# A change to a kernel

A Trainium2 kernel in raw Bass. Each change is traced through the code before it is run; then its result is given, and at the end why.

## The kernel

This version passes the check below. Parts that the changes do not touch are left out, as marked.

~~~python
from contextlib import ExitStack
import concourse.bass as bass
from concourse import mybir
F32 = mybir.dt.float32
F32R = mybir.dt.float32r
BF16 = mybir.dt.bfloat16
ALU = mybir.AluOpType
ACT = mybir.ActivationFunctionType
AXX = mybir.AxisListType.X
P = 128
T = 1024
D = 512
NT = T // P
KC = D // P
HALF = T // 2
NKV, G, DH = 8, 4, 16
# ... lines 17 to 29 left out
HT_W, ACT_W, WR_W = 0, 8192, 8192 + 22528
# ... lines 31 to 35 left out
HT_B = SB0
ACT_B = SB0 + 4 * ACT_W
WR_B = SB0 + 4 * WR_W
class Order:
    def __init__(self):
        self.n = 0
        self.at = {}
    def add(self, name):
        assert name not in self.at, name
        self.at[name] = (self.n, 0)
# ... lines 46 to 50 left out
    def before(self, name, turn=0):
        base, per = self.at[name]
        return base + turn * per if per else base
class Banks:
    def __init__(self):
        self.count = [0] * 8
        self.at = {}
        self.next = 0
    def add(self, name, bank=None):
        assert name not in self.at, name
# ... lines 61 to 63 left out
        self.at[name] = (bank, self.count[bank], 0)
        self.count[bank] += 1
    def loop(self, names, turns):
        start = list(self.count)
        mine = []
        for name in names:
            self.add(name)
            mine.append((name, *self.at[name][:2]))
# ... lines 72 to 76 left out
    def get(self, name, turn=0):
        b, c, per = self.at[name]
        return b, (c + turn * per if per else c)
# ... lines 80 to 84 left out
MIXER_POOL = list(MIXER)
# ... lines 86 to 88 left out
MIXER_POOL.remove(("out", 1, 1))
MIXER_POOL.insert(MIXER_POOL.index(("up", 1, 0)), ("out", 1, 1))
MIXER_POOL.remove(("ln", 0, 1))
# ... lines 92 to 94 left out
def plan():
# ... lines 96 to 100 left out
    for hf in range(2):
# ... lines 102 to 106 left out
    for hf in range(2):
        banks.add(("vT", hf))
    banks.attn = list(banks.count)
    banks.add("modT")
    for hf in range(2):
# ... lines 112 to 116 left out
    for t in range(NT):
# ... lines 118 to 120 left out
    for hf in range(2):
# ... lines 122 to 128 left out
    for hf in range(2):
        for m in range(2):
            banks.add(("eo", hf, m))
    for t in range(NT):
# ... lines 133 to 136 left out
    for kind, y, hf in MIXER:
# ... lines 138 to 163 left out
    for hf in range(2):
# ... lines 165 to 177 left out
    for hf in range(2):
# ... lines 179 to 196 left out
    pieces.add("hin")
    pieces.add("fcd")
    pieces.add("hout")
    pieces.add("wup")
    for c in range(3):
        pieces.add(("w13", c))
    pieces.loop([("w13", "L", 0), ("w13", "L", 1)], HC1 // 2 - 1)
    base = pieces.at[("w13", 0)][0]
    pieces.at[("w13", "even")] = (base + 2, 2)
    pieces.at[("w13", "last")] = (base + HC1 - 1, 0)
    for k in range(W2_PIECES):
        pieces.add(("w2", k))
    prods.loop([("up", j, hf) for j in range(2) for hf in range(2)], HC0 // 2)
    for hf in range(2):
        for j in range(2):
            prods.add(("g", "F", j, hf))
    prods.loop([("g", "L", j, hf) for j in range(2) for hf in range(2)], HC1 // 2 - 1)
    for hf in range(2):
        prods.add(("g", "E", 0, hf))
    return banks, pieces, prods
SUNITS = [(i, gp, kh) for i in range(NT) for gp in range(2) for kh in range(1 if i < 4 else 2)]
NS = len(SUNITS)
AHEAD = 6
CTX_AT = AHEAD + 2
def width(s):
    i, _, kh = SUNITS[s]
    return min(P * (i + 1), 512) if kh == 0 else P * (i - 3)
def slots_before(h, s=0):
    if isinstance(h, int) and h < 2:
        return h * (NS + 2) + s
    base = h * (NS + 4) - 4
    if s == "ctx":
        return base + CTX_AT
    return base + s + (2 if s >= CTX_AT else 0)
def ctx_at(n):
    if isinstance(n, int) and n >= NKV - 2:
        return slots_before(NKV) + 2 * (n - (NKV - 2))
    return slots_before(n + 2, "ctx")
def body_steps(nxt, nxt2, ctx):
    todo = []
    if nxt:
        for s in range(AHEAD, NS):
            if s == CTX_AT and ctx:
                todo.append(("ctx", -1, None, 1400))
            todo.append(("s", 1, s, 110 + 2 * width(s)))
        todo.append(("max", 1, None, 1600))
        todo.append(("mod", 1, None, 300))
    elif ctx:
        todo.append(("ctx", -1, None, 1400))
    if nxt2:
        todo += [("s", 2, s, 110 + 2 * width(s)) for s in range(AHEAD)]
# ... lines 248 to 272 stand in the diff
        cursor = [MISC_B]
        def at(name, shape, dt, offset=None):
            if offset is None:
                offset = cursor[0]
                size = 4 if dt in (F32, F32R) else 2
                for n in shape[1:]:
                    size *= n
                cursor[0] += (size + 31) // 32 * 32
            return nc.alloc_sbuf_tensor_at(name, shape, dt, offset=offset)
        def sem(name):
            return ctx.enter_context(nc.semaphore(name))
        AR = at("arena", [P, AR_WORDS], F32R, SB0)
        def ar(word, *dims):
            n = 1
            for d in dims:
                n *= d
            v = AR[:, word:word + n]
            if len(dims) == 2:
                v = v.rearrange("p (a b) -> p a b", b=dims[1])
            if len(dims) == 3:
                v = v.rearrange("p (a b c) -> p a b c", b=dims[1], c=dims[2])
            return v
        K = 256
        hT = [ar(HT_W, KC, T), ar(HT_W + KC * T, KC, T)]
        x = at("x", [P, NT, D], F32, X_B)
        xnb = at("xnb", [P, 4, D], F32, XN_B)
        raw = at("raw", [P, 2, 1024], F32, RAW_B)
        full = at("full", [P, 2, D], F32, FULL_B)
        Qst = at("Qst", [99, NKV, G, T], BF16, ACT_B)
        Kst = at("Kst", [99, NKV, T], BF16, ACT_B + 65536)
        vtok = at("vtok", [P, NT, P], F32, ACT_B + 81920)
        wq2 = at("wq2", [P, 1024], F32, ACT_B + 81920)
        vr = at("vr", [P, NT, 32], F32, ACT_B + 81920 + 4096)
        mt = at("mt", [32, 2, P], F32, ACT_B + 81920 + 5120)
        mparts = at("mparts", [32, 3, P], BF16, ACT_B + 81920 + 6144)
        maskb = at("maskb", [P, 2, P], BF16, ACT_B + 81920 + 7168)
        Wqkv = [ar(WR_W, KC, 768), ar(WR_W + 3072, KC, 768)]
        cosb = at("cosb", [P, T], F32, WR_B + 24 * 1024)
        sinb = at("sinb", [P, T], F32, WR_B + 28 * 1024)
        rsw = at("rsw", [P, 2, HALF], F32, WR_B + 32 * 1024)
        rq = [at(f"rq{k}", [P, HALF], F32, WR_B + b * 1024) for k, b in enumerate((36, 38, 46))]
        parts = [at(f"parts{k}", [P, 3, HALF], BF16, b)
# ... lines 315 to 326 stand in the diff
        u = [ar(ACT_W, HC0, T), ar(ACT_W + 32 * K, HC0, T)]
        lat = [ar(ACT_W + 64 * K, 2, T), ar(ACT_W + 72 * K, 2, T)]
        gg = at("gg", [P, D], F32, ACT_B + 80 * 1024)
        bb = at("bb", [P, D], F32, ACT_B + 82 * 1024)
        Wex = [ar(ACT_W + 84 * K, 2, LAT), ar(ACT_W + 86 * K, 2, LAT)]
        yb = at("yb", [P, 2, D], F32, ACT_B + 84 * 1024)
        gb0 = at("gb0", [P, D], F32, ACT_B + 40 * 1024)
        gb0t = at("gb0t", [P, D], F32, ACT_B + 42 * 1024)
        Wg = [ar(ACT_W + 60 * K, KC, NE), ar(ACT_W + 60 * K + 32, KC, NE)]
        lg = at("lg", [NE, T], F32, ACT_B + 56 * 1024)
# ... lines 337 to 343 stand in the diff
        xs = at("xs", [P, 2, T], F32, ACT_B + 12 * 1024)
        xsr = [ar(ACT_W + 20 * K, 2, T), ar(ACT_W + 28 * K, 2, T)]
        sz = at("sz", [P, 2, T], F32, ACT_B + 36 * 1024)
        yzr = [ar(ACT_W + 44 * K, 2, T), ar(ACT_W + 52 * K, 2, T)]
        sq = at("sq", [P, 2, T], F32, ACT_B + 60 * 1024)
        hob = [ar(ACT_W + 68 * K, T), ar(ACT_W + 72 * K, T)]
        hof = at("hof", [P, T], F32, ACT_B + 76 * 1024)
        yz = at("yz", [P, 2, T], F32, ACT_B + 80 * 1024)
        dg = at("dg", [P, 4, P], F32, WR_B + 8 * 1024)
        rb = at("rb", [P, HALF], F32, WR_B + 10 * 1024)
        Wdn = [ar(WR_W + 40 * K, KC, P), ar(WR_W + 42 * K, KC, P)]
        Whi = [ar(WR_W + 44 * K, 4, P), ar(WR_W + 46 * K, 4, P)]
        Wfd = [ar(WR_W, 2, 2, P), ar(WR_W + 2 * K, 2, 2, P)]
        Who = [ar(WR_W + 4 * K, 2, P), ar(WR_W + 5 * K, 2, P)]
        Wuo = [ar(WR_W + 12 * K, D), ar(WR_W + 14 * K, D)]
        rt = at("rt", [P, NT, D], F32, WR_B + 16 * 1024)
        Abc = at("Abc", [P, D], F32, WR_B + 32 * 1024)
        Bbc = at("Bbc", [P, D], F32, WR_B + 34 * 1024)
        t36 = at("t36", [P, D], F32, WR_B + 36 * 1024)
        t38 = at("t38", [P, D], F32, WR_B + 38 * 1024)
        gT = [ar(ACT_W, HC1, T), ar(ACT_W + 44 * K, HC1, T)]
        W13 = [[ar(WR_W + 16 * K * 0 + (8 * s) * K, 2, KC, P), ar(WR_W + (8 * s + 4) * K, 2, KC, P)] for s in range(2)]
        w2_at = [WR_W + (16 + 4 * k) * K for k in range(4)] + [WR_W + 4 * k * K for k in range(4)]
        w2_at += [HT_W + 4 * k * K for k in range(HC1 - 8)]
        W2 = [[ar(w, D), ar(w + 2 * K, D)] for w in w2_at]
        Ast = at("Ast", [LROWS, 2432], BF16, WR_B + 36 * 1024)
        Bst = at("Bst", [LROWS, 3328], BF16, WR_B + 36 * 1024 + 4864)
        gb1 = at("gb1", [P, D], F32, WR_B + 34 * 1024)
        gb1t = at("gb1t", [P, D], F32, WR_B + 32 * 1024)
        ident = at("ident", [P, P], F32)
        identb = at("identb", [P, P], BF16)
        sc32 = at("sc32", [P, KC, 2, 16], F32)
        cols = at("cols", [P, 18], F32)
        modc = at("modc", [P, 40], F32)
        mod0c = at("mod0c", [P, 8], F32)
        st = at("st", [P, 4, 6], F32)
        mv = at("mv", [P, 2, 4, 2], F32)
        ve = at("ve", [P, 4], F32)
        rs = at("rs", [P, 2, 4], F32)
        mh = at("mh", [P, 4], F32)
        hms = at("hms", [P, 4], F32)
        hrs = at("hrs", [P, 4], F32)
        yst = at("yst", [P, 2, 6], F32)
        ymv = at("ymv", [P, 2, 2], F32)
        yve = at("yve", [P, 2, 1], F32)
        yrs = at("yrs", [P, 2, 1], F32)
        sce = at("sce", [P, 9], F32)
        alf = at("alf", [P, 2], F32)
        mxp = at("mxp", [P, 2, G, NT], F32)
        nm = at("nm", [P, G * NT], F32)
        rec = at("rec", [P, 2, G, 4], F32)
        top = at("top", [P, NT, 8], F32)
        s2 = at("s2", [P, NT], F32)
        ones = at("ones", [P, P], F32)
        assert cursor[0] <= 229344, cursor[0]
        C_C, C_G, C_BD, C_CW, C_CB, C_D, C_NW = 0, 8, 9, 10, 12, 14, 16
        ps = ctx.enter_context(nc.psum_tensor("ps", [P, 8, 512], F32))
        qscr = nc.dram_tensor("q_parts", (3, DH, NKV, G, T), BF16, kind="Internal").ap()
        kscr = nc.dram_tensor("k_parts", (3, DH, NKV, T), BF16, kind="Internal").ap()
# ... lines 403 to 426 left out
        t_full, exp_done, pv_done = sem("scoresT_ready"), sem("exp_done"), sem("pv_done")
# ... lines 428 to 449 left out
        def filled(eng, job, turn=0):
            b, n = banks.get(job, turn)
            eng.wait_ge(full_b[b], n + 1)
            return b
        def evacuated(eng, job, turn=0):
            b, n = banks.get(job, turn)
            eng.wait_ge(read_b[b], n + 1)
        def bank_of(eng, job, turn=0):
            b, n = banks.get(job, turn)
            if not (isinstance(n, int) and n == 0):
# ... lines 460 to 474 left out
        class Chain:
# ... lines 476 to 491 left out
            def leave(self, turns):
                assert self.n - self.at == self.per, (self.n - self.at, self.per)
# ... lines 494 to 497 left out
        assert sum(n for _, n in Q_ROWS) == sum(K_ROWS) == 6
        block = ctx.enter_context(nc.Block())
        @block.sync
        def _(sp):
            def load_piece(name, src, cols_, turn=0):
                n = pieces.before(name, turn)
                s = piece_slot(name)
                if not (isinstance(n, int) and n < 2):
# ... lines 506 to 511 left out
            sp.dma_start(ident[:, :], a["ident"]).then_inc(ident_in, 16)
# ... lines 513 to 533 left out
            for k, (n0, n1) in enumerate(((0, 2), (2, NKV))):
# ... lines 535 to 540 left out
            b, n = banks.get(("qkv", 1, 5))
# ... lines 542 to 558 left out
            with sp.Fori(0, NKV - 3) as k:
                head_dmas(k + 2, True)
            head_dmas(NKV - 1, False)
            sp.wait_ge(modrow_out, 32 * NKV)
# ... lines 563 to 578 left out
            sp.wait_ge(s_read, ctx_at(NKV - 1) + 2)
# ... lines 580 to 589 left out
            filled(sp, ("routed", NT - 1))
# ... lines 591 to 614 left out
            sp.wait_ge(r_ready, NT)
# ... lines 616 to 622 left out
            for t in range(NT):
                evacuated(sp, ("down", t // 4, t % 4))
                sp.dma_start(out[t * P:(t + 1) * P, :], x[:, t, :]).then_inc(out_done, 16)
            sp.wait_ge(out_done, 16 * NT)
        @block.tensor
        def _(pe):
            def mm(outp, lhs, rhs, start, stop):
                return nc.tensor.matmul(outp, lhs, rhs, start=start, stop=stop, skip_group_check=True)
            def mm3(outp, lhs, rhs, start, stop):
                mm(outp, lhs[0], rhs[0], start, False)
                mm(outp, lhs[0], rhs[1], False, False)
                return mm(outp, lhs[1], rhs[0], False, stop)
            def hilo(pair, f):
                return f(pair[0]), f(pair[1])
            def ln_turn(L, hf):
                pe.wait_ge(ln_xn, 8 * L + 4 * hf + 4)
                for c in range(KC):
                    b = bank_of(pe, ("ln", L, hf, c))
                    for t in range(4):
                        last = nc.tensor.transpose(ps[:, b, t * P:(t + 1) * P], xnb[:, t, c * P:(c + 1) * P],
                                                   ident[:, :])
                    last.then_inc(full_b[b], 1)
            tok = [slice(0, HALF), slice(HALF, T)]
            def tl(t):
                return slice(t * P, (t + 1) * P)
# ... lines 648 to 650 left out
            for kc in range(KC):
                for q in range(4):
                    last = mm(ps[32 * q:32 * q + 32, b, 0:256], sc32[:, kc, :, :].rearrange("p l m -> p (l m)"), wm0[:, kc, 256 * q:256 * q + 256],
# ... lines 654 to 658 left out
            for k in range(2):
                last = nc.tensor.transpose(ps[:, b, k * P:(k + 1) * P], full[:, 0, k * P:(k + 1) * P], ident[:, :])
            last.then_inc(full_b[b], 1)
            ln_turn(0, 0)
            for hf in range(2):
                ln_split(pe, 0, hf)
                for m in range(6):
                    if hf == 0 and m == 0:
                        weights(pe, ("wqkv", 1))
                        pe.wait_ge(wq2_done, 1)
                    b = bank_of(pe, ("qkv", hf, m))
                    for kc in range(KC):
                        last = mm3(ps[:, b, :], hilo(Wqkv, lambda w: w[:, kc, m * P:(m + 1) * P]),
                                   hilo(hT, lambda h: h[:, kc, tok[hf]]), kc == 0, kc == KC - 1)
                    last.then_inc(full_b[b], 1)
                    if (hf, m) == (0, 0):
                        ln_turn(0, 1)
            for hf in range(2):
                evacuated(pe, ("qkv", hf, 5))
                b = bank_of(pe, ("vT", hf))
                for t in range(4):
                    last = nc.tensor.transpose(ps[:, b, tl(t)], full[:, hf, tl(t)], ident[:, :])
                last.then_inc(full_b[b], 1)
            def s_unit(h, s):
                slot = s % 2
                i, gp, kh = SUNITS[s]
                w = width(s)
                before = slots_before(h, s)
                if not isinstance(before, int) or before >= 2:
                    pe.wait_ge(s_read, before - 1)
                diag = kh == (0 if i < 4 else 1)
                for e in range(2):
                    o = ps[:, 2 * slot + e, :]
                    last = mm(o[:, 0:w], Qst[0:KROWS, bass.ds(h, 1), 2 * gp + e, i * P:(i + 1) * P]
                              .rearrange("p n t -> p (n t)"),
                              Kst[0:KROWS, bass.ds(h, 1), 512 * kh:512 * kh + w].rearrange("p n t -> p (n t)"),
                              True, not diag)
                    if diag:
                        last = mm(o[:, w - P:w], identb[:, :], maskb[:, 0, :], False, True)
                last.then_inc(s_full, 1)
            def max_turn(h):
                pe.wait_ge(s_read, slots_before(h, NS) - 1)
                pe.wait_ge(nm_ready, h + 1)
                nc.tensor.transpose(ps[0:32, 0, 0:P], nm[:, :], ident[:, :]).then_inc(s_full, 1)
            def mod_step(h):
                pe.wait_ge(s_read, slots_before(h, NS + 1) - 1)
                pe.wait_ge(wmr_in, 16 * h + 16)
                w = MODW // 4
                for kc in range(KC):
                    for q in range(4):
                        last = mm(ps[32 * q:32 * q + 32, 2, 0:w], sc32[:, kc, :, :].rearrange("p l m -> p (l m)"),
                                  wmr[:, kc, w * q:w * q + w], kc == 0, kc == KC - 1)
                last.then_inc(s_full, 1)
            def t_unit(n, k):
# ... lines 713 to 719 stand in the diff
                          Qst[:, bass.ds(n, 1), :, i * P:(i + 1) * P].rearrange("p n g t -> p (n g) t"),
                          True, i > j)
# ... lines 722 to 736 stand in the diff
                    pe.wait_ge(o_copied, 2 * n + b + 1)
                    for g in range(G):
                        last = nc.tensor.transpose(ps[:, 2 * b, tl(g)], ot[:, b, tl(g)], ident[:, :])
# ... lines 740 to 749 stand in the diff
                        elif what == "max":
                            max_turn(n + d)
                        elif what == "mod":
# ... lines 753 to 760 stand in the diff
            pe.wait_ge(k_ones, 3)
            pe.wait_ge(stack_in[0], 16 * 6)
            for s in range(NS):
                s_unit(0, s)
            max_turn(0)
            mod_step(0)
            for s in range(AHEAD):
                s_unit(1, s)
            pe.wait_ge(stack_in[1], 16 * 6)
            head_body(0, True, True, False)
            with pe.Fori(0, NKV - 3) as k:
# ... lines 772 to 777 stand in the diff
            b = bank_of(pe, "modT")
            nc.tensor.transpose(ps[:, b, 0:40], full[0:40, 1, 0:P], ident[0:40, 0:40]).then_inc(full_b[b], 1)
            for hf in range(2):
# ... lines 781 to 787 stand in the diff
                if t % 4 == 0:
                    for c in range(KC):
                        evacuated(pe, ("aT", t // 4, c))
                b = bank_of(pe, ("wo", t))
                for kc in range(KC):
                    last = mm3(ps[:, b, :], hilo(aTr, lambda h: h[:, kc, tl(t)]), hilo(Wo, lambda w: w[:, kc, :]),
                               kc == 0, kc == KC - 1)
                last.then_inc(full_b[b], 1)
                if t == 5:
                    ln_turn(1, 0)
            for hf in range(2):
                ln_split(pe, 1, hf)
                weights(pe, "gate")
                b = bank_of(pe, ("gate", hf))
                for kc in range(KC):
                    last = mm3(ps[0:NE, b, :], hilo(Wg, lambda w: w[:, kc, :]), hilo(hT, lambda h: h[:, kc, tok[hf]]),
                               kc == 0, kc == KC - 1)
                last.then_inc(full_b[b], 1)
                for m in range(2):
                    b = bank_of(pe, ("fc1", hf, m))
                    for kc in range(KC):
                        last = mm3(ps[:, b, :], hilo(Wf1, lambda w: w[:, m, kc, :]),
                                   hilo(hT, lambda h: h[:, kc, tok[hf]]), kc == 0, kc == KC - 1)
                    last.then_inc(full_b[b], 1)
                if hf == 0:
                    ln_turn(1, 1)
            evacuated(pe, ("gate", 0))
            evacuated(pe, ("gate", 1))
            b = bank_of(pe, "gateT")
            for t in range(NT):
                last = nc.tensor.transpose(ps[:, b, NE * t:NE * t + NE], lg[:, tl(t)], ident[0:NE, 0:NE])
            last.then_inc(full_b[b], 1)
            with pe.Fori(0, HC0 // 2) as i:
                for j in range(2):
                    weights(pe, ("up", j), i)
                    for hf in range(2):
                        b = bank_of(pe, ("up", j, hf), i)
                        for kc in range(KC):
                            last = mm3(ps[:, b, :], hilo(Wup[j], lambda w: w[:, kc, :]),
                                       hilo(hT, lambda h: h[:, kc, tok[hf]]), kc == 0, kc == KC - 1)
                        last.then_inc(full_b[b], 1)
            weights(pe, "expert")
            for hf in range(2):
                for m in range(2):
                    evacuated(pe, ("fc1", hf, m))
                for m in range(2):
                    b = bank_of(pe, ("eo", hf, m))
                    for kc in range(2):
                        last = mm3(ps[:, b, :], hilo(Wex, lambda w: w[:, kc, m * P:(m + 1) * P]),
                                   hilo(lat, lambda h: h[:, kc, tok[hf]]), kc == 0, kc == 1)
                    last.then_inc(full_b[b], 1)
            pe.wait_ge(pr_lo, 2 * HC0)
            for t in range(NT):
# ... lines 841 to 843 left out
                for kc in range(HC0):
                    last = mm3(ps[:, b, :], hilo(u, lambda h: h[:, kc, tl(t)]), hilo(Wd0, lambda w: w[:, kc, :]),
# ... lines 846 to 853 left out
                for kc in range(2):
                    last = mm3(ps[:, b, :], hilo(eo, lambda h: h[:, kc, tl(t)]), hilo(Wf2, lambda w: w[:, kc, :]),
# ... lines 856 to 859 left out
            def lora(name, c, turn=0):
                for which, (kind, o) in enumerate((("lora", 0), ("lora3", HC1 * P))):
                    b = bank_of(pe, (kind, *name), turn)
                    for kc in range(KC):
                        last = mm(ps[:, b, kc * P:(kc + 1) * P],
# ... lines 865 to 867 left out
            for kind, y, hf in MIXER:
# ... lines 869 to 896 left out
                elif kind == "out":
                    pe.wait_ge(sq_ready, 4 * y + 2 * hf + 2)
                    b = bank_of(pe, ("ssq", y, hf))
                    for t in range(4):
                        for kc in range(2):
                            last = mm(ps[:, b, t:t + 1], sq[:, kc, tl(4 * hf + t)], ones[:, 0:1], kc == 0, kc == 1)
# ... lines 903 to 909 left out
                elif kind == "scale":
                    pe.wait_ge(dg_ready, 2 * y + hf + 1)
                    b = bank_of(pe, ("rbc", y, hf))
                    mm(ps[:, b, :], ones[:, :], dg[:, :, :].rearrange("p t n -> p (t n)"), True, True)\
# ... lines 914 to 918 left out
                elif kind == "up":
# ... lines 920 to 923 left out
                    for t in range(4 * hf, 4 * hf + 4):
                        b = bank_of(pe, ("wup", t))
                        mm3(ps[:, b, :], hilo(hob, lambda h: h[:, tl(t)]), Wuo, True, True).then_inc(full_b[b], 1)
# ... lines 927 to 935 left out
            def lora2(c):
                b = bank_of(pe, ("lora2", c))
                mm(ps[:, b, :], Ast[:, 1024 + c * P:1024 + (c + 1) * P], Bst[:, 2 * HC1 * P:2 * HC1 * P + D], True, True)\
# ... lines 939 to 955 left out
            def down(q, c, t):
                b = bank_of(pe, ("down", q, t)) if c == 0 else banks.get(("down", q, t))[0]
                last = mm3(ps[:, b, :], hilo(gT, lambda h: h[:, c, tl(4 * q + t)]), W2[c], c == 0, c == HC1 - 1)
# ... lines 959 to 975 left out
        def _(act):
# ... lines 977 to 985 left out
                A(turned_chunk(c), ps[:, b, :], ACT.Identity, scale=scale, bias=bias).then_inc(read_b[b], 1)
            def split_hi(job, dst):
                b = filled(act, job)
                A(dst, ps[:, b, :], ACT.Copy).then_inc(sp_hi, 1)
            tok = [slice(0, HALF), slice(HALF, T)]
            act.wait_ge(c_in, 16)
            A(sce[:, :], cols[:, 0:9], ACT.Exp, scale=-1.0).then_inc(c_exp, 1)
            b = filled(act, "mod0")
            A(full[:, 0, 0:256], ps[:, b, 0:256], ACT.Copy).then_inc(read_b[b], 1)
            def wqkv_hi(k):
                if k < 2:
                    src = raw[:, raw_loaded(act, ("wqkv", k)), :]
                else:
                    act.wait_ge(wq2_in, 16)
                    src = wq2[:, :]
                A(Wqkv[0].rearrange("p c n -> p (c n)")[:, 1024 * k:1024 * k + 1024], src, ACT.Copy).then_inc(wq_hi, 1)
            wqkv_hi(0)
            evacuated(act, "mod0T")
            for c in range(2):
                ln_full(0, 0, c, mod0c[:, 4 + c:5 + c], mod0c[:, c:c + 1])
            wqkv_hi(1)
            wqkv_hi(2)
            for c in range(2, KC):
                ln_full(0, 0, c, mod0c[:, 4 + c:5 + c], mod0c[:, c:c + 1])
            for c in range(KC):
                ln_full(0, 1, c, mod0c[:, 4 + c:5 + c], mod0c[:, c:c + 1])
            for n in range(11):
                if n:
                    act.wait_ge(part_r, n)
                    A(parts[(n - 1) % 3][:, 1, :], rq[(n - 1) % 3][:, :], ACT.Copy).then_inc(part_m, 1)
                if n < 10:
                    act.wait_ge(rope_q, n + 1)
                    if n >= 3:
                        act.wait_ge(part_out[n % 3], 48 * (n // 3))
                    A(parts[n % 3][:, 0, :], rq[n % 3][:, :], ACT.Copy).then_inc(part_h, 1)
                if n % 5 == 4:
                    hf = n // 5
                    b = filled(act, ("qkv", hf, 5))
                    if hf == 0:
                        ln_split(act, 0, 1)
                    A(full[:, hf, :], ps[:, b, :], ACT.Copy).then_inc(read_b[b], 1)
            for s in range(3):
                act.wait_ge(part_out[s], 48 * (4 if s == 0 else 3))
            for k, (n0, n1) in enumerate(((0, 2), (2, NKV))):
                r = 0
                for part, n in Q_ROWS:
                    src = qscr[part, :, n0:n1, :, :].rearrange("d n g t -> d (n g t)")
                    act.dma_start(Qst[DH * r:DH * (r + n), n0:n1, :, :].rearrange("p n g t -> p (n g t)"),
                                  src.unsqueeze(0).to_broadcast([n, DH, (n1 - n0) * G * T])).then_inc(stack_in[k], 16)
                    r += n
            for hf in range(2):
                b = filled(act, ("vT", hf))
# ... lines 1038 to 1044 stand in the diff
                    A(ot[:, b, :], ps[:, 6 + b, :], ACT.Copy).then_inc(o_copied, 1)
            def head_body(n, first):
                for k in range(NTU):
                    if k == 2 and not first:
# ... lines 1049 to 1055 stand in the diff
            with act.Fori(0, NKV - 2) as k:
                head_body(k + 2, False)
            copy_ctx(NKV - 1)
            for hf in range(2):
                for c in range(KC):
                    split_hi(("aT", hf, c), aTr[0][:, c, tok[hf]])
            evacuated(act, "modT")
            for hf in range(2):
                for c in range(KC):
                    ln_full(1, hf, c, modc[:, 8 + c:9 + c], modc[:, 4 + c:5 + c])
                b = filled(act, ("gate", hf))
                A(lg[:, tok[hf]], ps[0:NE, b, :], ACT.Copy).then_inc(read_b[b], 1)
                for m in range(2):
                    split_hi(("fc1", hf, m), lat[0][:, m, tok[hf]])
            def relu_unit(i, j, hf):
                name = ("up", j, hf)
                s = prods.at[name][0] % 2
                b = filled(act, name, i)
                A(full[:, s, :], ps[:, b, :], ACT.Relu).then_inc(pr_first, 1)
                evacuated(act, name, i)
                A(u[0][:, bass.ds(2 * i + j, 1), tok[hf]].rearrange("p o n -> p (o n)"), xnb[:, s, :], ACT.Copy)\
                    .then_inc(pr_hi, 1)
            def down_hi(i, j):
                s = raw_loaded(act, ("down", j), i)
                A(Wd0[0][:, bass.ds(2 * i + j, 1), :].rearrange("p o n -> p (o n)"), raw[:, s, 0:D], ACT.Copy)\
                    .then_inc(dn_hi, 1)
            def up_turn(i, more):
                for j in range(2):
                    if j == 0:
                        down_hi(i, 1)
                    elif more:
                        down_hi(i + 1, 0)
                    for hf in range(2):
                        relu_unit(i, j, hf)
            ln_split(act, 1, 1)
            down_hi(0, 0)
            with act.Fori(0, HC0 // 2 - 1) as i:
                up_turn(i, True)
            up_turn(HC0 // 2 - 1, False)
            for hf in range(2):
                for m in range(2):
                    split_hi(("eo", hf, m), eo[0][:, m, tok[hf]])
            act.wait_ge(s_top, 1)
            for t in range(NT):
                if t == NT - 1:
                    act.wait_ge(y_var, t)
                    for c in range(KC):
                        ln_full(2, 0, c, modc[:, 20 + c:21 + c], modc[:, 16 + c:17 + c])
                    act.wait_ge(ln_lo_v, 2 * (2 * 2 + 0) + 2)
                elif t >= 2:
                    act.wait_ge(y_var, t - 1)
                b = filled(act, ("routed", t))
# ... lines 1108 to 1119 left out
            for kind, y, hf in MIXER:
                if kind == "ln":
                    act.wait_ge(y_var, NT)
# ... lines 1123 to 1161 left out
            filled(act, ("wup", NT - 1))
# ... lines 1163 to 1188 left out
        def _(dve):
# ... lines 1190 to 1221 left out
            def split_lo(order_n, job, hi, dst):
                dve.wait_ge(sp_hi, order_n + 1)
                b = banks.get(job)[0]
# ... lines 1225 to 1249 left out
            def first_modulation():
                dve.wait_ge(ident_in, 16)
                V.tensor_copy(identb[:, :], ident[:, :]).then_inc(k_ones, 1)
# ... lines 1253 to 1257 left out
            for hf in range(2):
# ... lines 1259 to 1265 left out
                V.memset(vr[:, :, 16:32], 1.0).then_inc(v_ones, 1)
                V.memset(Kst[KROWS:KROWS + 3, 3:NKV, :], 1.0).then_inc(k_ones, 1)
# ... lines 1268 to 1298 left out
            def maxima(h):
# ... lines 1300 to 1303 left out
                if not (isinstance(h, int) and h == 0):
# ... lines 1305 to 1312 left out
                if not (isinstance(h, int) and h == 0):
                    dve.wait_ge(modrow_out, 32 * h)
                V.tensor_copy(full[:, 0, 0:MODW // 4], ps[:, 2, 0:MODW // 4]).then_inc(s_read, 1)
            def ctx_norm(n):
                for b in range(2):
# ... lines 1318 to 1320 left out
                    V.tensor_tensor(att[:, 4 * b:4 * b + 4, bass.ds(n * G * DH, G * DH)]
# ... lines 1322 to 1324 left out
            def head_body(n, nxt, nxt2, ctx):
                for _, what, d, s in body_steps(nxt, nxt2, ctx):
# ... lines 1327 to 1340 left out
            with dve.Fori(0, NKV - 3) as k:
                chain.enter(k, 5)
                head_body(k + 1, True, True, True)
            chain.leave(NKV - 3)
            head_body(NKV - 2, True, False, True)
            dve.wait_ge(ga_in, 16)
            floor_gate(gabc[:, :], gtmp[:, :]).then_inc(ga_ready, 1)
            head_body(NKV - 1, False, False, True)
            ctx_norm(NKV - 1)
# ... lines 1350 to 1363 left out
            for t in range(NT):
# ... lines 1365 to 1385 left out
            for t in range(NT):
# ... lines 1387 to 1425 left out
            for t in range(NT + 1):
                if t == NT - 1:
                    ln_hi_(2, 0)
                if t < NT:
# ... lines 1430 to 1441 left out
                if t == NT:
# ... lines 1443 to 1449 left out
            dve.wait_ge(x_mlp, NT)
# ... lines 1451 to 1470 left out
            for kind, y, hf in MIXER:
# ... lines 1472 to 1474 left out
                elif kind == "in" and (y, hf) == (0, 1):
                    for t in range(4, NT):
# ... lines 1477 to 1509 left out
                elif kind == "dg":
# ... lines 1511 to 1513 left out
                    V.tensor_tensor(dg[:, :, :], ident[:, :].unsqueeze(1).to_broadcast([P, 4, P]),
# ... lines 1515 to 1595 left out
        def _(pool):
# ... lines 1597 to 1606 left out
                r = raw[:, s, at:at + n]
                link(tscopy(hi, r))
                ins = nc.gpsimd.tensor_tensor(lo, r, hi.bitcast(F32), ALU.subtract)
                if last:
                    ins.then_inc(piece_done, 1)
            count = nc.gpsimd.alloc_register("count_waited_for")
            def wait_before(sem_, value):
                if isinstance(value, int):
                    pool.wait_ge(sem_, value)
                else:
                    nc.gpsimd.reg_add(count, value, 0)
                    pool.wait_ge(consts, 1)
                    pool.wait_ge(sem_, count)
            def rstd(L, hf):
                pool.wait_ge(ln_var, 2 * L + hf + 1)
                nc.gpsimd.tensor_tensor(rs[:, hf, :], ve[:, :], mh[:, :], ALU.pow).then_inc(ln_rstd, 1)
            def ln_lo_(L, hf):
                for c in range(0, KC, 2):
                    n = 8 * L + 4 * hf + c
                    pool.wait_ge(ln_hi, n + 1)
                    nc.gpsimd.tensor_tensor(hT[1][:, c, tok[hf]], turned_chunk(c), hT[0][:, c, tok[hf]].bitcast(F32),
                                            ALU.subtract).then_inc(ln_lo_g, 1)
            wq = [w.rearrange("p c n -> p (c n)") for w in Wqkv]
            def wqkv_lo(k):
                pool.wait_ge(wq_hi, k + 1)
                cols_ = slice(1024 * k, 1024 * k + 1024)
                nc.gpsimd.tensor_tensor(wq[1][:, cols_], raw[:, piece_slot(("wqkv", k)), :], wq[0][:, cols_].bitcast(F32),
                                        ALU.subtract).then_inc(piece_done, 1)
            rstd(0, 0)
            wqkv_lo(0)
            wqkv_lo(1)
            ln_lo_(0, 0)
            rstd(0, 1)
            ln_lo_(0, 1)
            pool.wait_ge(trig_in, 32)
            for n in range(11):
                if n < 10:
                    pool.wait_ge(rope_sw, n + 1)
                    nc.gpsimd.tensor_tensor(rsw[:, n % 2, :], rsw[:, n % 2, :], sinb[:, tok[n // 5]], ALU.mult)\
                        .then_inc(rope_sin, 1)
                if n:
                    pool.wait_ge(part_m, n)
                    nc.gpsimd.tensor_tensor(parts[(n - 1) % 3][:, 2, :], rq[(n - 1) % 3][:, :], parts[(n - 1) % 3][:, 1, :],
                                            ALU.subtract).then_inc(part_l, 1)
            pool.wait_ge(lraw_in, 16)
            link(tscopy(lpart[:, 0, :], lraw[:, :]))
            link(nc.gpsimd.tensor_tensor(lraw[:, :], lraw[:, :], lpart[:, 0, :], ALU.subtract))
            link(tscopy(lpart[:, 1, :], lraw[:, :]))
            nc.gpsimd.tensor_tensor(lpart[:, 2, :], lraw[:, :], lpart[:, 1, :], ALU.subtract).then_inc(lpart_ready, 1)
            evacuated(pool, ("vT", 0))
            evacuated(pool, ("vT", 1))
# ... lines 1658 to 1664 stand in the diff
            head_v(NKV - 1)
            for j in range(KC):
                k, half = divmod(j, 2)
                if j == 0:
                    pool.wait_ge(ga_ready, 1)
                    pool.wait_ge(part_l, 10)
                if half == 0:
                    raw_loaded(pool, ("wo", k))
                r = raw[:, piece_slot(("wo", k)), D * half:D * half + D]
                link(nc.gpsimd.tensor_tensor(r, r, gabc[:, :], ALU.mult))
                split(("wo", k), D, Wo[0][:, j, :], Wo[1][:, j, :], loaded=True, last=half == 1, at=D * half)
            split("fc1", 1024, Wf1[0].rearrange("p a b c -> p (a b c)"), Wf1[1].rearrange("p a b c -> p (a b c)"))
            pool.wait_ge(s_read, ctx_at(NKV - 1) + 2)
            split("gate", KC * NE, Wg[0].rearrange("p a b -> p (a b)"), Wg[1].rearrange("p a b -> p (a b)"))
            split("expert", 2 * LAT, Wex[0].rearrange("p a b -> p (a b)"), Wex[1].rearrange("p a b -> p (a b)"))
            rstd(1, 0)
            ln_lo_(1, 0)
            rstd(1, 1)
            ln_lo_(1, 1)
            def up_pieces(turn, j):
                c = 2 * turn + j
                s = piece_slot(("up", j))
                if isinstance(turn, int) and turn == 0:
                    filled(pool, ("fc1", 1, 1))
                else:
                    filled(pool, ("up", j, 1), turn - 1)
                split(("up", j), D, Wup[j][0].rearrange("p a b -> p (a b)"), Wup[j][1].rearrange("p a b -> p (a b)"),
                      turn)
                pool.wait_ge(dn_hi, c + 1)
                nc.gpsimd.tensor_tensor(Wd0[1][:, bass.ds(c, 1), :].rearrange("p o n -> p (o n)"),
                                        raw[:, piece_slot(("down", j)), 0:D],
                                        Wd0[0][:, bass.ds(c, 1), :].rearrange("p o n -> p (o n)").bitcast(F32),
                                        ALU.subtract).then_inc(piece_done, 1)
            for j in range(2):
                up_pieces(0, j)
            with pool.Fori(0, HC0 // 2 - 1) as i:
                chain.enter(i, 2)
                for j in range(2):
                    up_pieces(i + 1, j)
            chain.leave(HC0 // 2 - 1)
            for j in range(2):
                filled(pool, ("up", j, 1), HC0 // 2 - 1)
            split("fc2", 1024, Wf2[0].rearrange("p a b -> p (a b)"), Wf2[1].rearrange("p a b -> p (a b)"))
            split("wdown", D, Wdn[0].rearrange("p a b -> p (a b)"), Wdn[1].rearrange("p a b -> p (a b)"))
            split("hin", D, Whi[0].rearrange("p a b -> p (a b)"), Whi[1].rearrange("p a b -> p (a b)"))
            pool.wait_ge(gg_ready, 1)
            pool.wait_ge(ln_xn, 16)
            for t in range(NT):
                nc.gpsimd.tensor_tensor(x[:, t, :], x[:, t, :], bb[:, :], ALU.add).then_inc(bb_added, 1)
                pool.wait_ge(y_var, t + 1)
                nc.gpsimd.tensor_tensor(yrs[:, t % 2, :], yve[:, t % 2, :], mh[:, 0:1], ALU.pow).then_inc(y_rstd, 1)
# ... lines 1716 to 1774 left out
def _rope(np):
# ... lines 1776 to 1785 left out
    return (np.tile(np.concatenate([cos, cos]), (NKV, 1)).astype(f),
            np.tile(np.concatenate([-sin, sin]), (NKV, 1)).astype(f))
def _layout(np, i):
# ... lines 1789 to 1794 left out
    wq = g("L0_attn_Wq").T.reshape(D, NKV, G, DH).transpose(0, 2, 1, 3).reshape(D, D)
# ... lines 1796 to 1798 left out
    d["ident"] = np.eye(P, dtype=np.float32)
# ... lines 1800 to 1854 left out
~~~

## The check

Each version is built for the chip and then run in the instruction-level simulator with its race detector on. The run must end, and the outputs must be finite and agree with the reference within bounds. A version can fail by a data race, a semaphore race, a deadlock, NaN or inf, wrong values, a read of memory that it has not written, or a refusal by the build. The simulator fills memory that was never written with NaN and refuses most reads of bytes that still belong to an earlier tile.

## Change 1, to the kernel above

~~~diff
--- before.py
+++ after.py
@@ -248,25 +248,29 @@
     total = sum(x[3] for x in todo)
     out, sofar = [], 0
     for what, d, s, cost in todo:
-        step = sofar * (NTU + 1) // max(total, 24000)
+        step = sofar * NTU // max(total, 24000)
         out.append((max(step, 3) if what == "ctx" else step, what, d, s))
         sofar += cost
     return out
+ROUNDS = NT + 1
 def transposed_units():
-    units, used = [], {}
-    for j in range(NT):
-        left = list(range(j, NT))
-        while left:
-            i = min(left, key=lambda i: (used.get(i % 4, -1), -i))
-            left.remove(i)
-            used[i % 4] = len(units)
-            units.append((j, i))
+    units = []
+    for r in range(ROUNDS):
+        for p in range(4):
+            units.append((r, p) if r <= p else (r - p - 1, NT - 1 - p))
     return units
+def strip(i):
+    return min(i, NT - 1 - i)
+def att_slot(i):
+    return i if i < 4 else NT + 3 - i
 TUNITS = transposed_units()
 NTU = len(TUNITS)
-LAG = 3
-PRING = 6
-assert NTU % PRING == 0 and NTU % 2 == 0
+PRING = 12
+assert NTU % PRING == 0 and NTU == 4 * ROUNDS
+for r in range(ROUNDS):
+    assert sorted(strip(i) for _, i in TUNITS[4 * r:4 * r + 4]) == list(range(4))
+for i in range(NT):
+    assert [j for j, k in TUNITS if k == i] == list(range(i + 1))
 def adaln_two_blocks(nc, a, out):
     banks, pieces, prods = plan()
     with ExitStack() as ctx:
@@ -315,12 +319,12 @@
                  for k, b in enumerate((WR_B + 40 * 1024, WR_B + 43 * 1024, XN_B))]
         wm0 = at("wm0", [P, KC, 1024], F32, ACT_B)
         wmr = at("wmr", [P, KC, MODW], F32, WR_B)
-        att = at("att", [P, NT, D], F32, HT_B)
-        pr = at("pr", [P, PRING, D], F32, HT_B + 16384)
-        ot = at("ot", [P, 2, D], F32, HT_B + 16384 + PRING * 2048)
+        att = at("att", [P, NT, D], F32, WR_B + 16 * 1024)
+        pr = at("pr", [P, PRING, D], F32, HT_B)
+        ot = at("ot", [P, 2, D], F32, HT_B + PRING * 2048)
         gabc = at("gabc", [P, D], F32, WR_B + 12 * 1024)
         gtmp = at("gtmp", [P, D], F32, WR_B + 14 * 1024)
-        Wo = [ar(WR_W + 24 * K, KC, D), ar(WR_W + 32 * K, KC, D)]
+        Wo = [ar(WR_W + 32 * K, KC, D), ar(WR_W + 40 * K, KC, D)]
         lraw = at("lraw", [P, 720], F32, XN_B)
         lpart = at("lpart", [P, 3, 720], BF16, XN_B + 2912)
         aTr = [ar(ACT_W, KC, T), ar(ACT_W + 16 * K, KC, T)]
@@ -337,7 +341,7 @@
         eo = [ar(HT_W, 2, T), ar(HT_W + 2048, 2, T)]
         Wd0 = [ar(WR_W, HC0, D), ar(WR_W + 16 * K, HC0, D)]
         Wf2 = [ar(WR_W + 32 * K, 2, D), ar(WR_W + 36 * K, 2, D)]
-        Wf1 = [ar(WR_W + 40 * K, 2, KC, P), ar(WR_W + 44 * K, 2, KC, P)]
+        Wf1 = [ar(WR_W, 2, KC, P), ar(WR_W + 4 * K, 2, KC, P)]
         Wup = [[ar(WR_W + (40 + 4 * s) * K, KC, P), ar(WR_W + (42 + 4 * s) * K, KC, P)] for s in range(2)]
         midf = at("midf", [P, T], F32, ACT_B)
         mid = [ar(ACT_W + 4 * K, T), ar(ACT_W + 8 * K, T)]
@@ -713,7 +717,7 @@
                 j, i = TUNITS[k]
                 if k == 0:
                     pe.wait_ge(mrow_in, 48 * n + 48)
-                if k >= 2:
+                if k >= 2 or not (isinstance(n, int) and n == 0):
                     pe.wait_ge(exp_done, n * NTU + k - 1)
                 o = ps[:, 4 + k % 2, :].rearrange("p (g t) -> p g t", g=G)
                 last = mm(o, Kst[:, bass.ds(n, 1), j * P:(j + 1) * P].rearrange("p n t -> p (n t)"),
@@ -722,15 +726,17 @@
                 if i == j:
                     last = mm(o, identb[:, :], maskb[:, 1, :].unsqueeze(1).to_broadcast([P, G, P]), False, True)
                 last.then_inc(t_full, 1)
-            def pv(n, k):
-                j, i = TUNITS[k]
-                if k == 0:
+            def pv_round(n, r):
+                if r == 0:
                     pe.wait_ge(vr_ready, n + 1)
                     if not (isinstance(n, int) and n == 0):
                         pe.wait_ge(o_copied, 2 * n)
-                pe.wait_ge(exp_done, n * NTU + k + 1)
-                q = 32 * (i % 4)
-                mm(ps[q:q + 32, 6 + i // 4, :], vr[:, j, :], pr[:, k % PRING, :], j == 0, j == i).then_inc(pv_done, 1)
+                pe.wait_ge(exp_done, n * NTU + 4 * r + 4)
+                for k in range(4 * r, 4 * r + 4):
+                    j, i = TUNITS[k]
+                    q = 32 * strip(i)
+                    last = mm(ps[q:q + 32, 6 + i // 4, :], vr[:, j, :], pr[:, k % PRING, :], j == 0, j == i)
+                last.then_inc(pv_done, 1)
             def ctx_turn(n, at):
                 for b in range(2):
                     pe.wait_ge(s_read, at + b - 1)
@@ -740,10 +746,14 @@
                     last.then_inc(s_full, 1)
             def head_body(n, nxt, nxt2, ctx):
                 todo = body_steps(nxt, nxt2, ctx)
-                for k in range(NTU + LAG):
-                    if k < NTU:
-                        t_unit(n, k)
-                    while todo and (todo[0][0] <= k or k == NTU + LAG - 1):
+                for k in range(NTU):
+                    t_unit(n, k)
+                    if k % 4 == 1:
+                        if k > 4:
+                            pv_round(n, k // 4 - 1)
+                        elif not (isinstance(n, int) and n == 0):
+                            pv_round(n - 1, ROUNDS - 1)
+                    while todo and (todo[0][0] <= k or k == NTU - 1):
                         _, what, d, s = todo.pop(0)
                         if what == "s":
                             s_unit(n + d, s)
@@ -753,8 +763,6 @@
                             mod_step(n + d)
                         else:
                             ctx_turn(n - 1, ctx_at(n - 1))
-                    if k >= LAG:
-                        pv(n, k - LAG)
             for b in range(8):
                 if banks.attn[b]:
                     pe.wait_ge(read_b[b], banks.attn[b])
@@ -772,6 +780,7 @@
                 head_body(k + 1, True, True, True)
             head_body(NKV - 2, True, False, True)
             head_body(NKV - 1, False, False, True)
+            pv_round(NKV - 1, ROUNDS - 1)
             ctx_turn(NKV - 1, ctx_at(NKV - 1))
             pe.wait_ge(s_read, ctx_at(NKV - 1) + 2)
             pe.wait_ge(modc_in, 32)
@@ -781,7 +790,7 @@
                 for c in range(KC):
                     b = bank_of(pe, ("aT", hf, c))
                     for t in range(4):
-                        last = nc.tensor.transpose(ps[:, b, tl(t)], att[:, 4 * hf + t, c * P:(c + 1) * P], ident[:, :])
+                        last = nc.tensor.transpose(ps[:, b, tl(t)], att[:, att_slot(4 * hf + t), c * P:(c + 1) * P], ident[:, :])
                     last.then_inc(full_b[b], 1)
             weights(pe, ("wo", 1))
             for t in range(NT):
@@ -1038,7 +1047,7 @@
                 A(vtok[:, 4 * hf:4 * hf + 4, :].rearrange("p t n -> p (t n)"), ps[:, b, :], ACT.Copy)\
                     .then_inc(read_b[b], 1)
             def copy_ctx(n):
-                act.wait_ge(pv_done, n * NTU + NTU)
+                act.wait_ge(pv_done, n * ROUNDS + ROUNDS)
                 if not (isinstance(n, int) and n == 0):
                     act.wait_ge(s_full, ctx_at(n - 1) + 2)
                 for b in range(2):
@@ -1049,7 +1058,7 @@
                         copy_ctx(n - 1)
                     act.wait_ge(t_full, n * NTU + k + 1)
                     if k >= PRING or not first:
-                        act.wait_ge(pv_done, n * NTU + k - PRING + 1)
+                        act.wait_ge(pv_done, n * ROUNDS + (k - PRING) // 4 + 1)
                     A(pr[:, k % PRING, :], ps[:, 4 + k % 2, :], ACT.Exp, scale=float(DH) ** -0.5).then_inc(exp_done, 1)
             head_body(0, True)
             head_body(1, False)
@@ -1658,7 +1667,7 @@
             pool.wait_ge(v_ones, 1)
             def head_v(n):
                 if not (isinstance(n, int) and n == 0):
-                    wait_before(pv_done, n * NTU)
+                    wait_before(pv_done, n * ROUNDS)
                 nc.gpsimd.tensor_copy(vr[:, :, 0:DH], vtok[:, :, bass.ds(n * DH, DH)]).then_inc(vr_ready, 1)
             with pool.Fori(0, NKV - 1) as n:
                 head_v(n)
~~~

### Trace

1. The hunks in order.
   - body_steps: the scale becomes `NTU`.
   - TUNITS is rebuilt in rounds, `PRING = 12`, LAG goes, and `strip` and `att_slot` are new.
   - att moves to WR 16–32 KiB, pr to HT 0–24, ot to HT 24–28, Wo to WR 32–48.
   - Wf1 moves to WR 0–8 KiB.
   - t_unit waits exp_done for k 0 and 1 in later heads.
   - pv becomes pv_round, on banks 6 and 7 and pv_done.
   - The PE head_body places rounds at k%4 == 1, with the last round carried into the next head.
   - A final pv_round is added, and aT reads att through att_slot.
   - copy_ctx, the exp loop and head_v count pv_done in ROUNDS.

2. TUNITS. r=0 gives (0,0),(0,1),(0,2),(0,3); r=1 gives (0,7),(1,1),(1,2),(1,3); r=4 gives (3,7),(2,6),(1,5),(0,4); r=8 gives (7,7),(6,6),(5,5),(4,4). That is 36 units, 36 % 12 = 0, and each i takes j = 0..i ascending, so the new asserts hold. The strips of i = 7,6,5,4 are 0,1,2,3, so every round uses four distinct strips.

3. Can one group's start clear another's sums? The Trainium skill's PSUM page puts the clear at bank × 32-partition quadrant. Group i owns bank `6 + i // 4` and quadrant `strip(i)`: bank 6 has quadrants 0..3 for i=0..3, and bank 7 has 3..0 for i=4..7. No pair repeats. j == 0 starts and j == i stops, once each per head. All 128 partitions of both banks are written before copy_ctx.

4. Does att come back in the right order? After the ot transpose, the columns of bank 6+b stand by strip, and ctx_norm writes slots `4 * b:4 * b + 4`. Token tile 4 has strip 3 in bank 7, so slot 7; `NT + 3 - i` = 7. Tile 7 gives 4. Tiles 0..3 are unchanged. The aT read uses this map.

5. The ring, exp against PV. exp unit k overwrites the slot of unit k−12. For head n, k=0 waits 9n + (−12)//4 + 1 = 9n−2. The earlier user is unit 24 of head n−1, round 6, and 9(n−1)+7 = 9n−2. k=3 gives the same; k=4 gives 9n−1; k=8 gives 9n, the carried round. k=12 waits 9n+1, which is round 0. k=35 waits 9n+6, round 5, which holds unit 23. Head 0 skips k<12.

   One increment sits on the last of four matmuls in different column tiles; the TensorE page says matmuls complete in program order and that a single increment on the last is sound.

6. Banks 4 and 5. Unit k reuses unit k−2's bank. In head n≥1, k=0 waits 36n−1, which is exp of unit 34 of the previous head; k=1 waits 36n, unit 35. The old pv waits covered this, and the extended condition replaces them. Head 0 relies on the `read_b` waits over `banks.attn`.

7. Does PE wait on itself? In head n: k=0 t_unit; k=1 t_unit, then `pv_round(n - 1, ROUNDS - 1)`, waiting exp_done 36n, which ACT finished before it touched head n. pv_done becomes 9n. ACT does exp 0 and 1 (needing 9n−2), then `copy_ctx(n - 1)` at k=2, waiting 9n and the s_full of ctx n−2, issued by PE in head n−1. PE at k=3 needs exp 1, and ctx_turn, held to step 3 or later, needs o_copied 2n−1 and 2n, both from that copy.

   Round 0 at k=5 waits vr_ready n+1, o_copied 2n and exp_done 36n+4. Pool's head_v(n) waits 9n, already reached. exp 12 needs round 0, placed at k=5, before unit 14 waits on exp 12. At k=33 round 7 waits exp 31. Unit 35's exp needs round 5, placed at k=25. No cycle.

8. At a head's start PE waits `mrow_in` with round 8 still unissued. Does the row maximum need that round? It needs max_turn(n), flushed at k=35 of head n−1, plus DVE and SP. The printed pv_done waiters are copy_ctx, exp and head_v only, and none of their waits that need that round feeds that path. The body of head_dmas is left out.

9. Ends. Head 0 at k=1 issues no round. The Fori covers heads 1..5, with n−1 = k as its expression. After head 7, `pv_round(NKV - 1, ROUNDS - 1)` brings 72, and copy_ctx(7) waits 7·9+9 = 72 before ctx_turn needs o_copied 15 and 16. Does round 0 overwrite banks 6 and 7 while ACT copies? o_copied 2n forbids it. vr is rewritten only after 9n, so the carried round still reads head n−1's V.

10. pr over hT. pr ends at 24 KiB and ot at 28, within 32. ACT's first exp follows `filled(act, ("vT", hf))`, and PE issues vT after all qkv matmuls, so hT is free. Later hT is rewritten for L=1 after ln_turn(1, 0), which PE issues after the last pv and ctx turns.

11. att at WR 16–32. Earlier tenants are Wqkv lo (12–24), cosb and sinb (24–32). ctx_norm(0) follows ctx_turn(0) in head 1, after the qkv matmuls and after the scores, which wait stack_in and so sit behind all rope work. gabc and gtmp end at 16. Later Wd0[1] covers 16–32, written by Pool after `filled(pool, ("fc1", 1, 1))`, behind the aT transposes on PE.

12. Wo at 32–48, over rsw, rq and parts. Pool waits `ga_ready` and `part_l` 10 before the split. ACT waits for all part_out before loading the stacks, and floor_gate follows DVE's head 6, so those readers are finished. Wup at 40–48 now replaces Wo[1] instead of Wf1; it waits for fc1 (1,1) to fill, issued after the wo matmuls. Wf2 comes later still.

13. Wf1 at 0–8 lies over wmr. Is wmr still read when Pool splits fc1? The last mod_step is head 7's, run in head 6's body. DVE's head_body(NKV - 2) takes that result before floor_gate raises ga_ready, and Pool waits for ga_ready ahead of the fc1 split. MODW is not printed; modc's 40 columns over eight heads suggest 640, so 10 KiB, short of gabc at 12.

    The other end: ACT's down_hi writes Wd0[0] over 0–16. It comes after `split_hi(("fc1", hf, m)...)` for hf=1, m=1, whose `filled` means the last Wf1 matmul is complete.

14. Steps: `sofar * NTU` stays within k ≤ 35 or is flushed at `k == NTU - 1`. The order of s, max, mod and ctx is unchanged, so DVE, which walks the same list, stays matched in its s_full and s_read counts.

15. No fault is found. The riskiest new access is Wf1 written over wmr, closed by `pool.wait_ge(ga_ready, 1)`; next is the carried round, closed by `pv_done` 9n in copy_ctx and head_v. The remaining doubt lies in left-out lines. The forecast is a pass.

Verdict before the run: it passes the check (chance of passing: 87 in 100).

### Result

The version passed the check. It also gave the right result on a Trainium2 chip.

## Why change 1 passed

A near version failed with a data race:

~~~text
PsumBankConflict: PSUM bank conflict (core 0): Activation READ(ps) and the earlier PE WRITE(ps) both use PSUM bank 4, partitions 0-31, and nothing orders them: the earlier instruction is PE instruction #498 and engine Activation is only synchronized with PE instructions through #494.
Prior Instruction I-1105 :  PE Matmult out=[dt.float32@ps_set+2048:[[4096, 128], [1, 512]]] in=[dt.bfloat16@maskb_61_set+128:[[256, 128], [0, 4], [1, 128]], dt.bfloat16@identb_104_set:[[128, 128], [1, 128]]] start_tensor_calc=False stop_tensor_calc=True tile_size=(128, 128) tile_position=(0, 0)  update:S[scoresT_ready]++1
[cut]
~~~

From that version to this one:

~~~diff
--- before.py
+++ after.py
@@ -718,5 +718,5 @@
                 if k == 0:
                     pe.wait_ge(mrow_in, 48 * n + 48)
-                if k >= 2:
+                if k >= 2 or not (isinstance(n, int) and n == 0):
                     pe.wait_ge(exp_done, n * NTU + k - 1)
                 o = ps[:, 4 + k % 2, :].rearrange("p (g t) -> p g t", g=G)
~~~

The tightest place is the head boundary in PSUM banks 4 and 5. Unit k writes bank `4 + k % 2`. In the starting kernel, `pv(n, k - LAG)` at the end of each head made PE wait for `exp_done` of all 36 units before the next head's unit 0. The change carries round 8 into the next head, where `pv_round(n - 1, ROUNDS - 1)` comes after `t_unit` 0 and 1, so that protection is gone.

The widened condition `if k >= 2 or not (isinstance(n, int) and n == 0):` restores it. Unit 0 of head n waits for 36n−1, the exp of the previous head's unit 34. Unit 1 waits for 36n, unit 35.

The near version kept `if k >= 2:`. Its message shows PE's mask matmul on bank 4 unordered with an Activation read. Unit 0 is (0,0), so it ends with that matmul and `scoresT_ready`. Likely the pair is this write and the exp of unit 34 in the head before; the message names neither head nor unit. The deciding rule, from the PSUM page and the message, is that two engines may not touch one bank and quadrant unordered. The near version on the chip: not run.

The trace in hindsight. Step 6 decided it: it asked about banks 4 and 5 across the head boundary, found 36n−1 for unit 34 and 36n for unit 35, and named the old pv waits that the condition replaces. That is the place where the near version broke. One detail of step 8 is false: `max_turn(n)` is not flushed at k=35 of head n−1. By the costs in `body_steps` it stands at step 26 in head 0 (17340·36 // 24000), at 27 in heads 1 to 5 and at 28 in head 6. That is earlier, so the step's conclusion does not change.

Step 8 rested on left-out lines (`head_dmas`), and step 13 inferred MODW as 640 from the 40 columns of modc. The pass shows no conflict in the simulated run from the carried round, from Wf1 over wmr, or from the moved att and Wo; the right result on the chip agrees.

To carry over. When a software pipeline carries its last consumer step into the next loop turn, list which waits that step gave the next turn's first producers, and check that each reused PSUM bank still has a wait that covers it.
